# A change to a kernel

A Trainium2 kernel in raw Bass. Each change is traced through the code before it is run; then its result is given, and at the end why.

## The inputs

From the reference program:

~~~python
kernel_name = 'mk_hybrid_d1_jaxref_r4_de6e15'
~~~

The reference program's inputs, by name, type and shape:

~~~text
L0_attn_a_x: float32 [8, 512, 256]
L0_attn_a_ln1_g: float32 [256]
L0_attn_a_ln1_b: float32 [256]
L0_attn_a_ln2_g: float32 [256]
L0_attn_a_ln2_b: float32 [256]
L0_attn_a_rms_w: float32 [256]
L0_attn_a_in_proj_w: float32 [256, 512]
L0_attn_a_conv_w: float32 [256, 4]
L0_attn_a_conv_b: float32 [256]
L0_attn_a_x_proj_w: float32 [256, 96]
L0_attn_a_dt_proj_w: float32 [64, 256]
L0_attn_a_dt_proj_b: float32 [256]
L0_attn_a_A_log: float32 [256, 16]
L0_attn_a_D_param: float32 [256]
L0_attn_a_out_proj_w: float32 [256, 256]
L0_attn_a_ffn_w1: float32 [256, 1024]
L0_attn_a_ffn_b1: float32 [1024]
L0_attn_a_ffn_w2: float32 [1024, 256]
L0_attn_a_ffn_b2: float32 [256]
L0_attn_b_w_att_val: float32 [16, 16, 16]
L0_attn_b_wv_w: float32 [256, 256]
L0_attn_b_wv_b: float32 [256]
L0_attn_b_out_w: float32 [256, 256]
L0_attn_b_out_b: float32 [256]
L0_ffn_wf: float32 [256, 256]
L0_ffn_uf: float32 [256, 256]
L0_ffn_bf: float32 [256]
L0_ffn_wi: float32 [256, 256]
L0_ffn_ui: float32 [256, 256]
L0_ffn_bi: float32 [256]
L0_ffn_wc: float32 [256, 256]
L0_ffn_uc: float32 [256, 256]
L0_ffn_bc: float32 [256]
L0_ffn_wo: float32 [256, 256]
L0_ffn_uo: float32 [256, 256]
L0_ffn_bo: float32 [256]
L0_ffn_in_c: float32 [256]
~~~

## The kernel

This version passes the check below. Parts that the changes do not touch are left out, as marked.

~~~python
import numpy as np
import concourse.bass as bass
from concourse import mybir
from contextlib import ExitStack
F32 = mybir.dt.float32
BF16 = mybir.dt.bfloat16
ALU = mybir.AluOpType
ACT = mybir.ActivationFunctionType
AXIS = mybir.AxisListType
P = 128
D = 256
NB, L = 8, 512
NT = L // P
NF = D // P
NS = 16
SG = 4
# ... lines 17 to 22 left out
NH, HD = 16, 16
HU = NH // 2
# ... lines 25 to 32 left out
ATT_ROWS = ["wv_b", "out_b", "bo"]
NUNIT = 16
UNITS = [(f, q, jj) for f in range(NF) for q in range(2) for jj in range(4)]
POOL_HC = [u for u, (f, q, jj) in enumerate(UNITS) if jj == 0 and q == 1]
QK_ROWS = {"q": [(0,), (0,), (0, 1), (1, 2)], "k": [(0, 1, 2), (0, 1), (0,)]}
NROW = 6 * HD
# ... lines 39 to 120 left out
def build(nc, t_in, out):
    ctx = ExitStack()
    with ctx:
        sem = lambda name: ctx.enter_context(nc.semaphore(name))
# ... lines 125 to 133 left out
        part_dram = [dram(f"parts{i}", (2, NF, 3, HD, HU, L), BF16) for i in range(2)]
# ... lines 135 to 137 left out
        def place(stack, name, *shape, dt=F32):
# ... lines 139 to 141 left out
            if len(shape) > 1:
                names = " ".join(f"d{i}" for i in range(len(shape)))
                v = v.rearrange(f"p ({names}) -> p {names}", **{f"d{i}": s for i, s in enumerate(shape)})
# ... lines 145 to 147 left out
        feat = lambda v: v.rearrange("p (f t) -> p f t", f=NF)
# ... lines 149 to 173 left out
        relu = [feat(v)[:, i, :] for v in (K0, G0, G1, G2) for i in range(2)]
# ... lines 175 to 194 left out
        on, oT = sb2("on", NT, HU * HD), sb2("oT", NF, L)
# ... lines 196 to 198 left out
        H0, H1, H2, H3 = (sb2(f"second{i}", NT * D) for i in range(4))
        A0, A1 = (sb2(f"attend{i}", NT * D) for i in range(2))
# ... lines 201 to 203 left out
        att_rows, cuo = sb2("att_rows", len(ATT_ROWS), D), sb2("cuo", NT, D)
        x2 = [sb2(f"x2_{i}", NT, D) for i in range(3)]
        xs = [sb2(f"xs{i}", NT, D) for i in range(2)]
        xw = [sb2(f"xw{i}", NT, D) for i in range(2)]
        A2 = sb2("attend2", NT * D)
# ... lines 209 to 211 left out
        qp = [sb3(f"qp{i}", HU, L, dt=BF16) for i in range(3)]
        kp = [sb3(f"kp{i}", HU, L, dt=BF16) for i in range(3)]
        parts = [sb3(f"parts_sb{i}", 3, NF, L, dt=BF16) for i in range(2)]
# ... lines 215 to 237 left out
        set_gate, cuo_pe, cuo_ok = sem("set_gate"), sem("cuo_pe"), sem("cuo_ok")
        c2_init, x2_in, xwo_in = sem("c2_init"), [sem(f"x2_in{i}") for i in range(2)], [sem(f"xwo_in{i}") for i in range(2)]
        xc2_ok, th2_ok, x2_ok, a_var, a_rstd, xa_ok, x2b_ok = (sem(n) for n in ("xc2_ok", "th2_ok", "x2_ok", "a_var", "a_rstd", "xa_ok", "x2b_ok"))
        m2_pe, m2_act, m2_dve, cast_ok, sub_ok, v_ok = (sem(n) for n in ("m2_pe", "m2_act", "m2_dve", "cast_ok", "sub_ok", "v_ok"))
        part_sent, qk_in = [sem(f"part_sent{i}") for i in range(4)], [sem(f"qk_in{i}") for i in range(3)]
        set_v, set_k = sem("set_v"), sem("set_k")
# ... lines 244 to 273 left out
        def sp_first(e):
# ... lines 275 to 291 left out
            def bc_load(b, q):
# ... lines 293 to 295 left out
                src = bc_dram[b % 2].rearrange("(c s q g) t -> s q c (g t)", c=2, s=SG, q=2)
                for c in range(2):
                    e.dma_start(bcb[q][:, c].rearrange("p g t -> p (g t)"),
                                src[:, q, c].unsqueeze(0).to_broadcast([EB, SG, 2 * L])).then_inc(bc_in[q], 16)
# ... lines 300 to 366 left out
        def dve_first(e, own):
# ... lines 368 to 376 left out
            def moments(src, st, m):
                for t in range(NT):
                    ins = e.bn_stats(st[:, t, :], src[:, t, :])
# ... lines 380 to 385 left out
            def front_moments(b):
# ... lines 387 to 391 left out
                e.tensor_scalar(f_rs[:, 0, :].unsqueeze(2), f_mv[:, :, 1:2], EPS, None, ALU.add)
                e.tensor_scalar(f_rs[:, 1, :].unsqueeze(2), f_mv[:, :, 1:2], 1.0 + EPS, EPS * EPS, ALU.mult, ALU.add).then_inc(f_var, 1)
            def front_square(b):
                e.wait_ge(sq_ok, b + 1)
                e.tensor_scalar(f_sq, f_sq, 1.0 / D, EPS, ALU.mult, ALU.add).then_inc(f_var, 1)
            def norm_moments(src, which, var):
                moments(src, bg_stats[which], bg_mv[which])
                e.tensor_scalar(bg_neg[which].unsqueeze(2), bg_mv[which][:, :, 0:1], -1.0, None, ALU.mult)
                e.tensor_scalar(bg_rs[which].unsqueeze(2), bg_mv[which][:, :, 1:2], EPS, None, ALU.add).then_inc(var, 1)
            def conv(b, f):
                w = lambda k: conv_half[:, f * TAPS + k:f * TAPS + k + 1]
                cv = feat(mid0)[:, f, :]
# ... lines 404 to 406 left out
                own.up(e.tensor_scalar(cv, xi_pad[:, f, TAPS - 1:], w(TAPS - 1), conv_half[:, 8 + f:9 + f], ALU.mult, ALU.add))
                for k in range(TAPS - 1):
                    e.wait_ge(own.sem, own.n)
                    ins = e.scalar_tensor_tensor(cv, xi_pad[:, f, k:k + L], w(k), cv, ALU.mult, ALU.add)
# ... lines 411 to 413 left out
            def mid_xc(b):
# ... lines 415 to 419 left out
                e.scalar_tensor_tensor(xc[b % 2], dd_out[:, :, 0, :], 1.0, feat(mid0), ALU.add, ALU.mult).then_inc(xc_ok, 1)
            def mid_sz(b):
                e.wait_ge(tanh_ok, 2 * b + 2)
                e.scalar_tensor_tensor(sz[b % 2], dd_out[:, :, 1, :], 1.0, sz[b % 2], ALU.add, ALU.mult).then_inc(sz_ok, 1)
            def mid_soft(b):
                ln, w_ = dd_out[:, :, 0, :], dd_out[:, :, 1, :]
                e.wait_ge(soft_ok, b + 1)
                own.up(e.scalar_tensor_tensor(w_, w_, 1.0, feat(mid0), ALU.subtract, ALU.subtract))
                own.up(e.tensor_tensor(ln, ln, feat(mid1), ALU.add))
                e.wait_ge(own.sem, own.n)
                e.tensor_tensor(ln, ln, w_, ALU.subtract).then_inc(d_ok, 1)
            def scan(b, u):
# ... lines 432 to 436 left out
                for g in range(2):
                    e.wait_ge(dA_ok, 2 * n + g + 1)
                    e.tensor_tensor_scan(to[:, g, :], a[:, g, :], h[:, g, :], 0.0, ALU.mult, ALU.add).then_inc(scan_ok, 1)
# ... lines 440 to 442 left out
            def gated(b, f):
# ... lines 444 to 446 left out
                own.up(e.scalar_tensor_tensor(bank(4), x, col("D", f), bank(4), ALU.mult, ALU.add))
# ... lines 448 to 450 left out
            def back_sum(b):
                e.wait_ge(xh_back_in, 16 * (b + 1))
                for u in range(2):
                    tiles = slice(2 * u, 2 * u + 2)
                    ring_done(e, "out", b, u)
                    e.tensor_tensor(xh_back[:, tiles, :], halves(ring("out", b, u)), xh_back[:, tiles, :], ALU.add).then_inc(r_dve, 1)
# ... lines 457 to 461 left out
            def back_new(b):
                e.wait_ge(xs_ok, b + 1)
                for u in range(2):
                    tiles = slice(2 * u, 2 * u + 2)
                    ring_done(e, "ffn_out", b, u)
                    e.tensor_tensor(x_back[:, tiles, :], halves(ring("ffn_out", b, u)), x_back[:, tiles, :], ALU.add).then_inc(r_dve, 1)
# ... lines 468 to 471 left out
            def gate_in(b):
                ring_out(e, "gi", b, 1)
                for f in range(NF):
                    e.wait_ge(gth_ok, 4 * b + f + 1)
                    e.scalar_tensor_tensor(feat(X1)[:, f, :], feat(X1)[:, f, :], 1.0, ring("gc", b, f), ALU.add, ALU.mult).then_inc(r_dve, 1)
            def gate_state(b):
# ... lines 478 to 481 left out
                for f in range(NF):
                    e.wait_ge(gth_ok, 4 * b + 4)
                    e.scalar_tensor_tensor(c_state[:, f, :], ring("gf", b, f), 1.0, c_state[:, f, :], ALU.add, ALU.mult).then_inc(r_dve, 1)
                ring_out(e, "gf", b, 1)
                e.scalar_tensor_tensor(c_state, c_state, 0.5, feat(X1), ALU.mult, ALU.add).then_inc(c_new, 1)
# ... lines 487 to 521 left out
        def act_first(e, own):
# ... lines 523 to 549 left out
            def front_turned(b):
                for f in range(NF):
                    ring_done(e, "fturn", b, f)
                    e.activation(feat(T1)[:, f, :], ring("fturn", b, f), ACT.Copy, scale=col("rms_w", f)).then_inc(r_act, 1)
# ... lines 554 to 565 left out
            def mid_th(b):
# ... lines 567 to 569 left out
                e.activation(dd_out[:, :, 0, :], feat(mid0), ACT.Tanh).then_inc(tanh_ok, 1)
# ... lines 571 to 578 left out
            def mid_dt(b):
                for f in range(NF):
                    ring_done(e, "dt", b, f)
                    e.activation(feat(mid0)[:, f, :], ring("dt", b, f), ACT.Abs, bias=col("dt_b", f))
                    e.activation(feat(mid1)[:, f, :], ring("dt", b, f), ACT.Relu, bias=col("dt_b", f)).then_inc(r_act, 1)
            def mid_soft(b):
# ... lines 585 to 588 left out
                own.up(e.activation(dd_out[:, :, 1, :], feat(mid0), ACT.Identity, bias=1.0))
# ... lines 590 to 604 left out
            def apply(src, dst, which, done):
                for t in range(NT):
                    ins = e.activation(dst[:, t, :], src[:, t, :], ACT.Identity, scale=bg_rs[which][:, t:t + 1], bias=bg_nb[which][:, t:t + 1])
# ... lines 608 to 613 left out
            def back_turned(b):
                for f in range(NF):
                    ring_done(e, "bturn", b, f)
                    e.activation(feat(K1)[:, f, :], ring("bturn", b, f), ACT.Identity, scale=col("ln2_g", f),
# ... lines 618 to 627 left out
            def gate_turned(b):
                for f in range(NF):
                    ring_done(e, "gturn", b, f)
                    e.activation(feat(X0)[:, f, :], ring("gturn", b, f), ACT.Copy).then_inc(r_act, 1)
# ... lines 632 to 635 left out
            def gate_i(b):
                for f in range(NF):
                    ring_done(e, "gi", b, f)
                    e.activation(feat(X1)[:, f, :], ring("gi", b, f), ACT.Tanh, bias=half_bias[:, 2 + f:3 + f], scale=0.5).then_inc(r_act, 1)
# ... lines 640 to 700 left out
        def pool_first(e, own):
# ... lines 702 to 707 left out
            for f in range(NF):
                e.wait_ge(c_init, 1)
                e.tensor_scalar(c_state[:, f, :], c_state[:, f, :], in_c2[:, f:f + 1], None, ALU.add).then_inc(c_init, 1)
# ... lines 711 to 723 left out
            def front_scale(b):
# ... lines 725 to 727 left out
                e.tensor_tensor(tok(T0), tok(T0), over_tiles(row("ln1_b")), ALU.add).then_inc(h_ok, 1)
                e.wait_ge(h_ok, b + 1)
                e.wait_ge(xn_ok, b + 1)
                e.tensor_tensor(x_front, x_front, tok(T0), ALU.add).then_inc(xh_ok, 1)
# ... lines 732 to 749 left out
            def back_residual(b):
                e.wait_ge(x_back_in, 16 * (b + 1))
                own.up(e.tensor_tensor(x_back, x_back, over_tiles(row("ffn_b2")), ALU.add))
                e.wait_ge(own.sem, own.n)
                ring_out(e, "out", b, 1)
                e.tensor_tensor(x_back, x_back, xh_back, ALU.add).then_inc(xs_ok, 1)
# ... lines 756 to 786 left out
        def pe_first(e):
            e.wait_ge(w_small, 64)
            def turn(src, f, to):
                for t in range(NT):
                    ins = e.transpose(to[:, t * P:(t + 1) * P], src[:, t, f * P:(f + 1) * P], ident)
                return ins
            def product(to, terms):
                for k, (l, r) in enumerate(terms):
# ... lines 795 to 800 left out
            def turned(name, b, src):
                for f in range(NF):
                    ring_free(e, name, b, f)
                    turn(tok(src), f, ring(name, b, f)).then_inc(r_pe, 1)
# ... lines 805 to 807 left out
            def mid_in(b, name, part):
# ... lines 809 to 811 left out
                for f in range(NF):
                    ring_free(e, name, b, f)
                    w = slice(part * D + f * P, part * D + (f + 1) * P)
                    product(ring(name, b, f), [(w_in[:, k, w], feat(T1)[:, k, :]) for k in range(NF)]).then_inc(r_pe, 1)
# ... lines 816 to 843 left out
            def back_first(b, c):
# ... lines 845 to 850 left out
                product(ring(name, b, k), [(w1[:, j, c * P:(c + 1) * P], feat(K1)[:, j, :]) for j in range(NF)]).then_inc(r_pe, 1)
# ... lines 852 to 861 left out
            def gate_xwo(b):
# ... lines 863 to 865 left out
                for u in range(2):
                    ring_free(e, "xwo", b, u)
                    token_product(ring("xwo", b, u), u, feat(X0), wo).then_inc(r_pe, 1)
            def gate_one(b, name, g):
# ... lines 870 to 874 left out
                for f in range(NF):
                    ring_free(e, name, b, f)
                    w = slice(g * D + f * P, g * D + (f + 1) * P)
                    product(ring(name, b, f), [(wx[:, j, w], feat(X0)[:, j, :]) for j in range(NF)]
# ... lines 879 to 889 left out
                    gate_xwo(i - 2)
                    gate_one(i - 2, "gi", 1)
                if mid:
                    mid_in(i + 1, "z", 1)
                if back:
                    back_turn(i - 1)
                if mid:
                    mid_xp(i + 1)
                if s:
                    sums(i, 0)
                if back:
                    for c in range(4):
                        back_first(i - 1, c)
                if mid:
                    mid_dt(i + 1)
                if back:
                    for c in range(4, 8):
                        back_first(i - 1, c)
                if s:
                    sums(i, 1)
                if gate:
                    gate_one(i - 2, "gc", 2)
                if back:
                    back_second(i - 1, 0)
                if s:
                    sums(i, 2)
                if back:
                    back_second(i - 1, 1)
                if gate:
                    gate_one(i - 2, "gf", 0)
                if front_:
                    front(i + 2)
        PLACE, WHO = second_uses()
        misc = lambda name: bank(2 + PLACE[name] % 3)
        def misc_done(e, name):
            e.wait_ge(m2_pe, PLACE[name] + 1)
        def misc_out(e, name):
            k = PLACE[name]
            if WHO[k] == "act":
                e.wait_ge(m2_act, WHO[:k + 1].count("act"))
            else:
                e.wait_ge(m2_dve, WHO[:k + 1].count("dve"))
        def misc_free(e, name):
            k = PLACE[name] - 3
            if k >= 0:
                if WHO[k] == "act":
                    e.wait_ge(m2_act, WHO[:k + 1].count("act"))
                else:
                    e.wait_ge(m2_dve, WHO[:k + 1].count("dve"))
        def scores_at(p, s):
            u, n = (p + 1, 16 + s) if s < 16 else (p + 2, s - 16)
            return (u, n) if 0 <= u < NU else None
        def sp_second(e):
            e.wait_ge(yT_ok, 2 * NB)
            e.wait_ge(xh_sent[(NB - 1) % 4], 16 * ((NB - 1) // 4 + 1))
            e.dma_start(w_v, kn(t_in["w_v"])).then_inc(w_att, 16)
            e.dma_start(att_rows, t_in["att_rows"].partition_broadcast(P)).then_inc(w_att, 16)
            e.dma_start(w_o, kn(t_in["w_o"])).then_inc(w_att, 16)
            e.dma_start(w_q, t_in["w_q"].rearrange("p (f m) -> p f m", f=NF)).then_inc(w_att, 16)
            def x_load(b):
                i = b % 2
                if b >= 2:
                    e.wait_ge(x2_ok, b - 1)
                e.wait_ge(x1_sent[i], 16 * (b // 2 + 1))
                e.dma_start(xs[i], rows_of(x1_dram[b])).then_inc(x2_in[i], 16)
                e.wait_ge(xwo1_sent[i], 16 * (b // 2 + 1))
                e.dma_start(xw[i], rows_of(xwo1_dram[b])).then_inc(xwo_in[i], 16)
            def send(b, n, c):
                i = b % 2
                if b >= 2:
                    for u in (2 * b - 4, 2 * b - 3):
                        e.wait_ge(qk_in[u % 3], 112 * (u // 3 + 1))
                k = 2 if n == 0 else 0
                if c == 0:
                    e.wait_ge(cast_ok, 4 * b + k + 1)
                elif c == 1:
                    e.wait_ge(cast_ok, 4 * b + k + 2)
                else:
                    e.wait_ge(sub_ok, 4 * b + k + 2)
                for f in range(NF):
# ... lines 970 to 980 stand in the diff
                        e.dma_start(dst[block], part_dram[b % 2][n, f, cs[0]:cs[-1] + 1].rearrange("c e h t -> (c e) h t")
                                    ).then_inc(qk_in[s], 16)
                        r = block.stop
            x_load(0)
            x_load(1)
            for p in range(-3, NU + 2):
                b, odd = p // 2, p % 2
                if 0 <= p + 2 < NU:
                    fetch(p + 2)
                if odd and b + 2 < NB:
                    if b + 3 < NB and b + 3 >= 2:
                        x_load(b + 3)
                    for c in range(3):
                        send(b + 2, 1, c)
                if not odd and 0 <= b - 1 < NB:
                    misc_out(e, ("o", b - 1, 1))
                    e.dma_start(rows_of(x3_dram[b - 1]), x2[(b - 1) % 3]).then_inc(x3_sent[(b - 1) % 2], 16)
                if 0 <= p + 1 < NU:
                    u = p + 1
                    e.wait_ge(nm_ok, u + 1)
                    if u >= 2:
                        e.wait_ge(nm_in[(u - 2) % 3], 16 * ((u - 2) // 3 + 1))
                    e.dma_start(max_dram[u % 2].rearrange("c r t -> r c t"), nm_parts[0:NSC]).then_inc(nm_sent, 16)
                    e.wait_ge(nm_sent, 16 * (u + 1))
                    if u >= 3:
                        e.wait_ge(st_pe, NSC * (u - 2))
                    e.dma_start(qp[u % 3][NROW:NROW + 3, :, :],
                                max_dram[u % 2].rearrange("c (h r) t -> c h (r t)", h=HU)).then_inc(nm_in[u % 3], 16)
                if odd and b + 2 < NB:
                    for c in range(3):
                        send(b + 2, 0, c)
                if not odd and 0 <= b - 1 < NB:
                    misc_out(e, ("xwo", b - 1, 1))
                    e.dma_start(rows_of(xwo2_dram[b - 1]), tok(H2)).then_inc(xwo2_sent[(b - 1) % 2], 16)
            e.wait_ge(pv_pe, 8 * NU)
            e.wait_ge(x2_ok, NB)
            for b in range(NB):
                e.wait_ge(x3_sent[b % 2], 16 * (b // 2 + 1))
                e.dma_start(out_x[b], rows_of(x3_dram[b])).then_inc(out_in[b], 16)
                e.wait_ge(xwo2_sent[b % 2], 16 * (b // 2 + 1))
                e.dma_start(out_xwo[b], rows_of(xwo2_dram[b])).then_inc(out_in[b], 16)
            for b in range(NB):
                e.wait_ge(out_ok, b + 1)
                e.dma_start(out[b].rearrange("(t p) d -> p t d", p=P), out_x[b]).then_inc(out_sent[b % 2], 16)
            for i in range(2):
# ... lines 1026 to 1033 stand in the diff
                e.tensor_tensor(cuo[:, 2 * u:2 * u + 2, :], halves(bank(5 + u)), att_rows[:, 2, :].unsqueeze(1).to_broadcast([P, 2, D]),
                                ALU.add).then_inc(cuo_ok, 1)
            for i in range(2):
                e.wait_ge(x1_sent[i], 16 * NB // 2)
                e.wait_ge(xwo1_sent[i], 16 * NB // 2)
            def spread(src, which, var):
                for t in range(NT):
                    ins = e.bn_stats(stats[which][:, t, :], src[:, t, :])
                own.up(ins)
                e.wait_ge(own.sem, own.n)
                for t in range(NT):
                    ins = e.bn_aggr(mv[which][:, t, :], stats[which][:, t, :])
                own.up(ins)
                e.wait_ge(own.sem, own.n)
                e.tensor_scalar(rstd[which].unsqueeze(2), mv[which][:, :, 1:2], EPS, None, ALU.add).then_inc(var, 1)
            def apply(src, dst, which):
                for t in range(NT):
                    ins = e.tensor_scalar(dst[:, t, :], src[:, t, :], mv[which][:, t, 0:1], rstd[which][:, t:t + 1],
                                          ALU.subtract, ALU.mult)
                return ins
            used = Count(max_dve)
            def top(p, s):
                u, n = scores_at(p, s)
                e.wait_ge(max_pe, used.n + 1)
                if n == 0 and u >= 2:
                    e.wait_ge(nm_ok, u - 1)
                used.up(e.tensor_reduce(mx[u % 2][:, n:n + 1], bank(used.n % 2), AXIS.X, ALU.max))
            def minus(u):
                e.wait_ge(max_pe, used.n + 1)
                if u > 0:
                    e.wait_ge(nm_sent, 16 * u)
                used.up(e.tensor_scalar(nm[0:NSC, :], bank(used.n % 2)[0:NSC, 0:P], -1.0, None, ALU.mult))
                e.wait_ge(used.sem, used.n)
                own.up(e.tensor_copy(nm_parts[0:NSC, 0, :], nm[0:NSC, :]))
            def minus_part(u, c):
                e.wait_ge(own.sem, own.n)
                own.up(e.tensor_tensor(nm[0:NSC, :], nm[0:NSC, :], nm_parts[0:NSC, c - 1, :], ALU.subtract))
                e.wait_ge(own.sem, own.n)
                ins = e.tensor_copy(nm_parts[0:NSC, c, :], nm[0:NSC, :])
                if c == 2:
                    ins.then_inc(nm_ok, 1)
                else:
                    own.up(ins)
            def values_out(u, q):
                e.wait_ge(pv_pe, 8 * u + 4 * q + 4)
                if u >= 2 and q == 0:
                    misc_done(e, ("ends", u - 2, 1))
                e.tensor_copy(ot[u % 2][:, q, :], bank(7)).then_inc(ot_ok, 1)
            def divide(u):
                for k in range(2):
                    misc_done(e, ("ends", u, k))
                    p5 = misc(("ends", u, k)).rearrange("p (t h e) -> p t h e", t=2, e=VW)
                    own.up(e.reciprocal(rden[:, 2 * k:2 * k + 2, :].unsqueeze(3), p5[:, :, :, HD:HD + 1]))
                    e.wait_ge(own.sem, own.n)
                    if u > 0:
                        misc_done(e, ("on", u - 1))
                    for t in (2 * k, 2 * k + 1):
                        ins = e.tensor_tensor(on[:, t, :].rearrange("p (h e) -> p h e", e=HD), p5[:, t % 2, :, 0:HD],
                                              rden[:, t, :].unsqueeze(2).to_broadcast([P, HU, HD]), ALU.mult)
                    ins.then_inc(m2_dve, 1)
            def x3_add(b, k):
                if k == 0:
                    e.wait_ge(x2b_ok, b + 1)
                tiles = slice(2 * k, 2 * k + 2)
                misc_done(e, ("o", b, k))
                ins = e.tensor_tensor(x2[b % 3][:, tiles, :], halves(misc(("o", b, k))), x2[b % 3][:, tiles, :], ALU.add)
                ins.then_inc(m2_dve, 1)
            def x3_stats(b):
                misc_out(e, ("o", b, 1))
                spread(x2[b % 3], 1, g_var)
            def x3_apply(b):
                e.wait_ge(g_rstd, b + 1)
# ... lines 1106 to 1111 stand in the diff
            def front_apply(b):
                e.wait_ge(a_rstd, b + 1)
                if b > 0:
# ... lines 1115 to 1121 stand in the diff
                    misc_out(e, ("q", b, 1))
                else:
                    e.wait_ge(sub_ok, 4 * b + (1 if n else 3))
                if c == 0 and b > 0:
                    e.wait_ge(part_sent[2 * n + (b - 1) % 2], 96 * ((b - 1) // 2 + 1))
                e.tensor_copy(parts[n][:, c, :, :], src).then_inc(cast_ok, 1)
            def v_add(b, k):
                if b == 0 and k == 0:
                    e.wait_ge(set_v, 4)
                    e.wait_ge(w_att, 64)
                if b >= 2 and k == 0:
                    e.wait_ge(pv_pe, 8 * (2 * b - 2))
                misc_done(e, ("v", b, k))
                ps = halves(misc(("v", b, k)))
                for t in (2 * k, 2 * k + 1):
                    ins = e.tensor_tensor(v_sb[b % 2][:, t, :, 0:HD], ps[:, t % 2, :].rearrange("p (h e) -> p h e", e=HD),
                                          att_rows[:, 0, :].rearrange("p (h e) -> p h e", e=HD), ALU.add)
                ins.then_inc(m2_dve, 1)
            def gate_p(b):
                misc_out(e, ("gc", b, 1))
                e.scalar_tensor_tensor(H0, H0, 1.0, H3, ALU.add, ALU.mult).then_inc(p2_ok, 1)
            def gate_sum(b):
                misc_out(e, ("gf", b, 1))
                if b == 0:
                    e.wait_ge(c2_init, 1 + NF)
                else:
                    e.wait_ge(c2_new, b)
                own.up(e.scalar_tensor_tensor(feat(H3), feat(H3), 1.0, c_state, ALU.add, ALU.mult))
                e.wait_ge(own.sem, own.n)
                e.wait_ge(p2_ok, b + 1)
                e.scalar_tensor_tensor(c_state, feat(H3), 0.5, feat(H0), ALU.mult, ALU.add).then_inc(c2_new, 1)
            for p in range(-3, NU + 2):
                b, odd = p // 2, p % 2
                end, front, gate = 0 <= p - 1 < NU, odd and b + 2 < NB, 0 <= b - 1 < NB
                for s in range(NSC):
                    if scores_at(p, s):
                        top(p, s)
# ... lines 1159 to 1164 stand in the diff
                    if s == 6 and end:
                        divide(p - 1)
                    if s == 10 and front:
                        cast(b + 2, 1, 0)
                    if s == 12 and not odd and end:
                        x3_add(b - 1, 0)
                    if s == 13 and front:
                        cast(b + 2, 1, 1)
                    if s == 14 and not odd and end:
                        x3_add(b - 1, 1)
# ... lines 1175 to 1180 stand in the diff
                        minus(p + 1)
                    if 0 <= p + 1 < NU and s in (18, 19):
                        minus_part(p + 1, s - 17)
                    if s == 18 and not odd and 0 <= b + 1 < NB:
                        v_add(b + 1, 1)
                    if s == 18 and not odd and gate:
# ... lines 1187 to 1192 stand in the diff
                        gate_p(b - 1)
                    if s == 31 and odd and gate:
                        gate_sum(b - 1)
            for u in range(2):
                e.wait_ge(cuo_pe, 3 + u)
                e.tensor_tensor(cuo[:, 2 * u:2 * u + 2, :], halves(bank(2 + u)), att_rows[:, 2, :].unsqueeze(1).to_broadcast([P, 2, D]),
                                ALU.add).then_inc(cuo_ok, 1)
            def out_sum(b):
                e.wait_ge(out_in[b], 32)
                if b == 0:
                    e.wait_ge(cuo_ok, 4)
                e.tensor_tensor(out_xwo[b], out_xwo[b], cuo, ALU.add).then_inc(out_dve, 1)
            def out_add(b):
                e.wait_ge(out_tanh, b + 1)
                e.tensor_tensor(out_x[b], out_x[b], out_xwo[b], ALU.add).then_inc(out_ok, 1)
            out_sum(0)
            out_sum(1)
            for b in range(NB):
                if b + 2 < NB and (b + 2) % 3 != 2:
                    out_sum(b + 2)
                out_add(b)
        def act_second(e, own):
            for i in range(2):
                e.wait_ge(x1_sent[i], 16 * NB // 2)
                e.wait_ge(xwo1_sent[i], 16 * NB // 2)
            e.wait_ge(c_new, NB)
            def weigh(p, s):
                n = NSC * p + s
                e.wait_ge(st_pe, n + 1)
                if n >= NPW:
                    e.wait_ge(pv_pe, (n - NPW) // 4 + 1)
                e.activation(pw[n % NPW], bank(5 + n % 2), ACT.Exp, scale=HD ** -0.5).then_inc(exp_ok, 1)
            def front_tanh(b):
                e.wait_ge(xc2_ok, b + 1)
                e.activation(xw[b % 2], xw[b % 2], ACT.Tanh).then_inc(th2_ok, 1)
            def front_turned(b):
                if b > 0:
                    misc_done(e, ("v", b - 1, 1))
                    e.wait_ge(sub_ok, 4 * (b - 1) + 1)
                for f in range(NF):
                    misc_done(e, ("turn", b, f))
                    e.activation(feat(A1)[:, f, :], misc(("turn", b, f)), ACT.Copy).then_inc(m2_act, 1)
            def front_q(b):
                if b > 0:
                    e.wait_ge(sub_ok, 4 * (b - 1) + 3)
                for f in range(NF):
                    misc_done(e, ("q", b, f))
                    e.activation(feat(A2)[:, f, :], misc(("q", b, f)), ACT.Copy).then_inc(m2_act, 1)
            def on_out(u):
                misc_done(e, ("on", u))
                if u >= 2:
                    misc_done(e, ("o", u // 2 - 1, 1))
                e.activation(oT[:, u % 2, :], misc(("on", u)), ACT.Copy).then_inc(m2_act, 1)
            def gate_turned(b):
                for f in range(NF):
                    misc_done(e, ("gturn", b, f))
                    e.activation(feat(H1)[:, f, :], misc(("gturn", b, f)), ACT.Copy).then_inc(m2_act, 1)
            def gate_xwo(b):
                if b > 0:
                    e.wait_ge(xwo2_sent[(b - 1) % 2], 16 * ((b - 1) // 2 + 1))
                for k in range(2):
                    misc_done(e, ("xwo", b, k))
                    e.activation(tok(H2)[:, 2 * k:2 * k + 2, :], halves(misc(("xwo", b, k))), ACT.Copy).then_inc(m2_act, 1)
            def gate_act(b, f, name, dst, scale, bias):
                misc_done(e, (name, b, f))
                if name == "gf":
                    e.wait_ge(p2_ok, b + 1)
                if name == "gc" and b > 0:
                    e.wait_ge(c2_new, b)
                e.activation(feat(dst)[:, f, :], misc((name, b, f)), ACT.Tanh, bias=bias(f), scale=scale).then_inc(m2_act, 1)
            bias_i, bias_c, bias_f = lambda f: half_bias[:, 2 + f:3 + f], lambda f: col("bc", f), lambda f: half_bias[:, f:f + 1]
            for p in range(-3, NU + 2):
                b, odd = p // 2, p % 2
                end, front, gate = 0 <= p - 1 < NU, odd and b + 2 < NB, 0 <= b - 1 < NB
                for s in range(NSC):
                    if 0 <= p < NU:
                        weigh(p, s)
                    if s == 0 and front:
                        front_tanh(b + 2)
                    if s == 3 and odd and gate:
                        gate_act(b - 1, 1, "gi", H0, 0.5, bias_i)
                    if s == 8 and front:
                        front_turned(b + 2)
                    if s == 9 and end:
                        on_out(p - 1)
                    if s == 12 and front:
                        front_q(b + 2)
                    if s in (17, 21) and odd and gate:
                        gate_act(b - 1, (s - 17) // 4, "gc", H3, 1.0, bias_c)
                    if s == 22 and not odd and gate:
                        gate_turned(b - 1)
                    if s == 27 and not odd and gate:
                        gate_xwo(b - 1)
                    if s in (26, 30) and odd and gate:
                        gate_act(b - 1, (s - 26) // 4, "gf", H3, 0.5, bias_f)
                    if s == 31 and not odd and gate:
                        gate_act(b - 1, 0, "gi", H0, 0.5, bias_i)
            for b in range(NB):
                if b % 3 == 2:
                    e.wait_ge(out_pool, b // 3 + 1)
                else:
                    e.wait_ge(out_dve, b + 1 - (b + 1) // 3)
                e.activation(out_xwo[b], out_xwo[b], ACT.Tanh).then_inc(out_tanh, 1)
        def pool_second(e, own):
            e.wait_ge(yT_ok, 2 * NB)
            for i in range(2):
                e.memset(v_sb[i], 0.0).then_inc(set_v, 1)
# ... lines 1300 to 1305 stand in the diff
                e.memset(c_state, 0.0).then_inc(c2_init, 1)
                for f in range(NF):
                    e.wait_ge(c2_init, 1)
                    e.tensor_scalar(c_state[:, f, :], c_state[:, f, :], in_c2[:, f:f + 1], None, ALU.add).then_inc(c2_init, 1)
            def power(which, var, n, done):
# ... lines 1311 to 1316 stand in the diff
                e.wait_ge(x2_in[b % 2], 16 * (b // 2 + 1))
                if b >= 3:
                    e.wait_ge(xr2_ok, b - 2)
                    e.wait_ge(x3_sent[(b - 3) % 2], 16 * ((b - 3) // 2 + 1))
                e.tensor_tensor(x2[b % 3], xs[b % 2], xw[b % 2], ALU.add).then_inc(x2_ok, 1)
            def front_bias(b):
                e.wait_ge(xa_ok, b + 1)
                e.tensor_tensor(x2[b % 3], x2[b % 3], over_tiles(att_rows[:, 1, :]), ALU.add).then_inc(x2b_ok, 1)
            def sub(b, n, c):
                if c == 1:
                    e.wait_ge(cast_ok, 4 * b + (1 if n else 3))
                    if n:
                        misc_done(e, ("turn", b, 1))
                    else:
                        e.wait_ge(sub_ok, 4 * b + 2)
                    e.tensor_tensor(feat(A0), feat(A1 if n else A2), parts[n][:, 0, :, :], ALU.subtract).then_inc(sub_ok, 1)
                else:
                    e.wait_ge(cast_ok, 4 * b + (2 if n else 4))
                    e.tensor_tensor(parts[n][:, 2, :, :], feat(A0), parts[n][:, 1, :, :], ALU.subtract).then_inc(sub_ok, 1)
            for p in range(-3, NU + 2):
# ... lines 1337 to 1349 stand in the diff
                    power(1, g_var, b, g_rstd)
            for b in range(2, NB, 3):
                e.wait_ge(out_in[b], 32)
                e.wait_ge(cuo_ok, 4)
                e.tensor_tensor(out_xwo[b], out_xwo[b], cuo, ALU.add).then_inc(out_pool, 1)
        def pe_second(e):
            def turn(src, f, to):
                for t in range(NT):
                    ins = e.transpose(to[:, t * P:(t + 1) * P], src[:, t, f * P:(f + 1) * P], ident)
                return ins
            def product(to, terms):
                for k, (l, r) in enumerate(terms):
                    ins = e.matmul(to, l, r, start=k == 0, stop=k == len(terms) - 1)
                return ins
            def token_product(to, u, lhsT, rhs):
                for t in (2 * u, 2 * u + 1):
                    ins = product(halves(to)[:, t % 2, :], [(lhsT[:, k, t * P:(t + 1) * P], rhs[:, k, :]) for k in range(NF)])
                return ins
            def final_state(banks):
                for u in range(2):
                    token_product(bank(banks[u]), u, c_state, uo).then_inc(cuo_pe, 1)
            e.wait_ge(c_new, NB)
            final_state((5, 6))
            e.wait_ge(set_k, 3)
            e.wait_ge(w_att, 64)
            used = Count(max_pe)
            def score(p, s):
                u, n = scores_at(p, s)
                h, t = divmod(n, NT)
                if n == 0:
                    e.wait_ge(qk_in[u % 3], 112 * (u // 3 + 1))
                if used.n >= 2:
                    e.wait_ge(max_dve, used.n - 1)
                used.up(e.matmul(bank(used.n % 2), qp[u % 3][0:NROW, h, t * P:(t + 1) * P], kp[u % 3][0:NROW, h, :], start=True, stop=True))
            def max_turn(u):
                e.wait_ge(max_dve, used.n - 1 if u + 1 < NU else used.n)
                used.up(e.transpose(bank(used.n % 2)[0:NSC, 0:P], mx[u % 2], ident))
            def shifted(u, s):
                n = NSC * u + s
                q, kt, h = s // 16, s // 4 % 4, s // 16 * 4 + s % 4
                if s == 0:
                    e.wait_ge(nm_in[u % 3], 16 * (u // 3 + 1))
                if n >= 2:
                    e.wait_ge(exp_ok, n - 1)
                else:
                    e.wait_ge(cuo_ok, 2)
                e.matmul(bank(5 + n % 2), kp[u % 3][0:NROW + 3, h, kt * P:(kt + 1) * P], qp[u % 3][0:NROW + 3, h, :],
                         start=True, stop=True).then_inc(st_pe, 1)
            def values(u, g):
                b, f, q, kt = u // 2, u % 2, g // 4, g % 4
                e.wait_ge(exp_ok, NSC * u + 4 * g + 4)
                if g == 0:
                    misc_out(e, ("v", b, 1))
                if kt == 0 and 2 * u + q > 0:
                    e.wait_ge(ot_ok, 2 * u + q)
                for hh in range(4):
                    ins = e.matmul(bank(7)[hh * VW:(hh + 1) * VW, :], v_sb[b % 2][:, kt, f * HU + q * 4 + hh, :],
                                   pw[(NSC * u + 4 * g + hh) % NPW], start=kt == 0, stop=kt == NT - 1)
                ins.then_inc(pv_pe, 1)
            def end_turn(u, k):
                e.wait_ge(ot_ok, 2 * u + 2)
                misc_free(e, ("ends", u, k))
                for t in (2 * k, 2 * k + 1):
                    for q in range(2):
                        at = (t % 2 * 2 + q) * P
                        ins = e.transpose(misc(("ends", u, k))[:, at:at + P], ot[u % 2][:, q, t * P:(t + 1) * P], ident)
                ins.then_inc(m2_pe, 1)
            def end_on(u):
                misc_out(e, ("ends", u, 1))
                misc_free(e, ("on", u))
                for t in range(NT):
                    ins = e.transpose(misc(("on", u))[:, t * P:(t + 1) * P], on[:, t, :], ident)
                ins.then_inc(m2_pe, 1)
            def token_tile(name, b, t, lhsT, rhs):
                k = t // 2
                if t % 2 == 0:
                    misc_free(e, (name, b, k))
                ins = product(halves(misc((name, b, k)))[:, t % 2, :], [(lhsT[:, j, t * P:(t + 1) * P], rhs[:, j, :]) for j in range(NF)])
                if t % 2 == 1:
                    ins.then_inc(m2_pe, 1)
# ... lines 1430 to 1433 left out
            def front_turn(b, f):
                e.wait_ge(xa_ok, b + 1)
                misc_free(e, ("turn", b, f))
                turn(tok(A0), f, misc(("turn", b, f))).then_inc(m2_pe, 1)
            def front_q(b, f):
                misc_out(e, ("turn", b, 1))
                misc_free(e, ("q", b, f))
                product(misc(("q", b, f)), [(w_q[:, f, :], feat(A1)[:, f, :])]).then_inc(m2_pe, 1)
            def gate_turn(b, f):
                e.wait_ge(xr2_ok, b + 1)
                misc_free(e, ("gturn", b, f))
                turn(tok(H0), f, misc(("gturn", b, f))).then_inc(m2_pe, 1)
            def gate_xwo(b, t):
                if t == 0:
                    misc_out(e, ("gturn", b, 1))
                token_tile("xwo", b, t, feat(H1), wo)
            def gate_term(b, name, g, f, k):
# ... lines 1451 to 1457 left out
                l, r = (wx[:, k, w], feat(H1)[:, k, :]) if k < 2 else (uh[:, k - 2, w], c_state[:, k - 2, :])
# ... lines 1459 to 1461 left out
            for p in range(-3, NU + 2):
                b, odd = p // 2, p % 2
                end, front, gate = 0 <= p - 1 < NU, odd and b + 2 < NB, 0 <= b - 1 < NB
                for s in range(NSC):
# ... lines 1466 to 1489 left out
                    if 15 <= s < 19 and not odd and 0 <= b + 1 < NB:
                        token_tile("v", b + 1, s - 15, feat(A1), w_v)
# ... lines 1492 to 1566 left out
~~~

## The check

Each version is built for the chip and then run in the instruction-level simulator with its race detector on. The run must end, and the outputs must be finite and agree with the reference within bounds. A version can fail by a data race, a semaphore race, a deadlock, NaN or inf, wrong values, a read of memory that it has not written, or a refusal by the build. The simulator fills memory that was never written with NaN and refuses most reads of bytes that still belong to an earlier tile. The race detector takes semaphore waits and drains, with what follows from them, as order. Queue order serves between TensorE's matmuls and transposes, except in the row-tile case below; on another engine it does not order a compute instruction's write after an earlier compute instruction's read, whatever the distance. It also counts as data races, when nothing orders them, two engines on one PSUM bank and 32-partition quadrant, reads included; two matmuls from different row tiles of one tiling mode into one bank and quadrant; and two Pool instructions in which different Q7 cores both read or both write the same 16 partitions, the cores being counted from each operand's start partition. A wait on an engine's compute instruction covers its earlier compute instructions. Most reads of SBUF or PSUM bytes last written under another tensor's name are refused, padding included.

## Change 1, to the kernel above

~~~diff
--- before.py
+++ after.py
@@ -970,11 +970,10 @@
                     e.dma_start(part_dram[i][n, f, c].rearrange("e h t -> h e t"), parts[n][:, c, f]).then_inc(part_sent[2 * n + i], 16)
             def fetch(u):
                 b, f, s = u // 2, u % 2, u % 3
-                for n in range(2):
-                    e.wait_ge(part_sent[2 * n + b % 2], 96 * (b // 2 + 1))
                 if u >= 3:
                     e.wait_ge(st_pe, NSC * (u - 2))
-                for n, (name, dst) in enumerate([("q", qp[s]), ("k", kp[s])]):
+                for n, name, dst in ((1, "k", kp[s]), (0, "q", qp[s])):
+                    e.wait_ge(part_sent[2 * n + b % 2], 96 * (b // 2 + 1))
                     r = 0
                     for cs in QK_ROWS[name]:
                         block = slice(r, r + len(cs) * HD)
@@ -1026,8 +1025,6 @@
                 e.wait_ge(out_sent[i], 16 * NB // 2)
         def dve_second(e, own):
             e.wait_ge(yT_ok, 2 * NB)
-            for i in range(3):
-                e.memset(kp[i][NROW:NROW + 3], 1.0).then_inc(set_k, 1)
             e.wait_ge(w_att, 64)
             for u in range(2):
                 e.wait_ge(cuo_pe, u + 1)
@@ -1106,6 +1103,21 @@
                 if b > 0:
                     e.wait_ge(c2_new, b)
                 apply(x2[b % 3], tok(H0), 1).then_inc(xr2_ok, 1)
+            def first_x2():
+                e.wait_ge(cuo_ok, 2)
+                e.wait_ge(xwo_in[0], 16)
+                e.tensor_tensor(xw[0], xw[0], cuo, ALU.add).then_inc(xc2_ok, 1)
+                e.wait_ge(th2_ok, 1)
+                e.wait_ge(x2_in[0], 16)
+                e.tensor_tensor(x2[0], xs[0], xw[0], ALU.add).then_inc(x2_ok, 1)
+            def first_sub(c):
+                if c == 1:
+                    e.wait_ge(cast_ok, 3)
+                    e.wait_ge(sub_ok, 2)
+                    e.tensor_tensor(feat(H0), feat(A2), parts[0][:, 0, :, :], ALU.subtract).then_inc(sub_ok, 1)
+                else:
+                    e.wait_ge(cast_ok, 4)
+                    e.tensor_tensor(parts[0][:, 2, :, :], feat(H0), parts[0][:, 1, :, :], ALU.subtract).then_inc(sub_ok, 1)
             def front_stats(b):
                 e.wait_ge(x2_ok, b + 1)
                 spread(x2[b % 3], 0, a_var)
@@ -1115,7 +1127,10 @@
                     e.wait_ge(sub_ok, 4 * b)
                 apply(x2[b % 3], tok(A0), 0).then_inc(xa_ok, 1)
             def cast(b, n, c):
-                src = feat(A0) if c else feat(A1 if n else A2)
+                if c:
+                    src = feat(H0) if b == 0 and n == 0 else feat(A0)
+                else:
+                    src = feat(A1 if n else A2)
                 if c == 0 and n == 1:
                     misc_out(e, ("turn", b, 1))
                 elif c == 0:
@@ -1159,6 +1174,8 @@
                     if s == 3 and end:
                         values_out(p - 1, 1)
                     if s == 1 and front:
+                        if b + 2 == 0:
+                            first_x2()
                         front_stats(b + 2)
                     if s == 5 and front:
                         front_apply(b + 2)
@@ -1175,6 +1192,8 @@
                         x3_stats(b - 1)
                     if s == 14 and front:
                         cast(b + 2, 0, 0)
+                        if b + 2 == 0:
+                            first_sub(1)
                     if s == 16 and not odd and 0 <= b + 1 < NB:
                         v_add(b + 1, 0)
                     if 0 <= p + 1 < NU and s == 17:
@@ -1187,6 +1206,8 @@
                         x3_apply(b - 1)
                     if s == 18 and front:
                         cast(b + 2, 0, 1)
+                        if b + 2 == 0:
+                            first_sub(2)
                     if s == 20 and 0 <= p < NU:
                         values_out(p, 0)
                     if s == 23 and odd and gate:
@@ -1300,6 +1321,12 @@
             for i in range(2):
                 e.wait_ge(set_v, i + 1)
                 e.memset(v_sb[i][:, :, :, HD:HD + 1], 1.0).then_inc(set_v, 1)
+            e.wait_ge(set_v, 4)
+            for i in range(3):
+                if i > 0:
+                    e.wait_ge(set_k, i)
+                e.memset(kp[i][NROW:NROW + 3], 1.0).then_inc(set_k, 1)
+            e.wait_ge(set_k, 3)
             e.wait_ge(w_att, 64)
             e.wait_ge(cuo_ok, 2)
             def restart():
@@ -1311,6 +1338,8 @@
                 e.wait_ge(var, n)
                 e.tensor_tensor(rstd[which], rstd[which], neg_half[:, 0:NT], ALU.pow).then_inc(done, 1)
             def front_x2(b):
+                if b == 1:
+                    e.wait_ge(sub_ok, 4)
                 e.wait_ge(xwo_in[b % 2], 16 * (b // 2 + 1))
                 e.tensor_tensor(xw[b % 2], xw[b % 2], cuo, ALU.add).then_inc(xc2_ok, 1)
                 e.wait_ge(th2_ok, b + 1)
@@ -1337,13 +1366,18 @@
                 b, odd = p // 2, p % 2
                 front, gate = odd and b + 2 < NB, not odd and 0 <= b - 1 < NB
                 if front:
-                    front_x2(b + 2)
+                    if b + 2 > 0:
+                        front_x2(b + 2)
                     power(0, a_var, b + 3, a_rstd)
-                    front_bias(b + 2)
+                    if b + 2 > 0:
+                        front_bias(b + 2)
                     sub(b + 2, 1, 1)
                     sub(b + 2, 1, 2)
-                    sub(b + 2, 0, 1)
-                    sub(b + 2, 0, 2)
+                    if b + 2 > 0:
+                        sub(b + 2, 0, 1)
+                        sub(b + 2, 0, 2)
+                    else:
+                        front_bias(0)
                 if p == -3:
                     restart()
                 if gate:
~~~

### Trace

1. The hunks, in diff order.
- `fetch`: the `part_sent` wait moves inside the loop, the `st_pe` wait comes first, and kp is loaded before qp.
- `dve_second` head: three memsets of kp rows 96..98 go away.
- `first_x2` and `first_sub` are new on Vector. They touch xw[0], xs[0], cuo, x2[0], H0, A2 and parts[0], and raise semaphores xc2_ok, x2_ok and sub_ok.
- `cast`: H0 is the source for b=0, n=0, c=1.
- Vector loop calls: s=1, 14 and 18, only when b+2==0.
- `pool_second` head: the kp memsets with set_k arrive.
- `front_x2`: b=1 waits sub_ok 4.
- Pool loop: at b+2=0 it skips front_x2 and the n=0 subs, and front_bias(0) moves last.

2. `fetch` counts. q has 4 row groups and k has 3, so a fetch adds 7*16 = 112 to `qk_in[s]`, as every wait expects. For u=0, `part_sent[2] >= 96` guards k and `part_sent[0] >= 96` guards q. Each `send` adds 16 for each f, so three c values give 96. Both sends were issued at p=-3 and fetch(0) comes at p=-2, so SP waits on DMAs it has already issued. For u=3, `st_pe >= 32` still precedes both loads, and shifted(0) follows score(0) on PE, so kp[0] and qp[0] are free. For u=15, b=7, the waits are 96*4 on part_sent[3] and [1], the totals after b=1,3,5,7. No k load reads n=0 data, since the source is `part_dram[b % 2][n, ...]` with n=1.

3. Could `qk_in` now be met by different increments? In send(b), the wait for u=2b-4 shares a semaphore with fetch(2b-1), issued earlier. That fetch starts with `st_pe >= NSC*(2b-3)`, which implies score(2b-4) had passed its 112-count wait. The earlier total is complete before new increments begin.

4. kp memsets on Pool. `e.wait_ge(set_v, 4)` comes first: two memsets give 1 and 2, and the two column memsets give 3 and 4. The v_sb memsets cover 128 partitions, where core 6 writes 96..111. The kp memsets start at 96, where core 0, counted from the operand's start, writes. The Trainium skill (GPSIMD reference) says consecutive Pool instructions do not order the cores, so a wait is needed, and set_v 4 is that wait. The three kp memsets are chained by `wait_ge(set_k, i)`, and `wait_ge(set_k, 3)` stands before any later full-width Pool instruction. PE waits set_k 3 before its first score, and set_k still reaches 3. DMA writes kp only in rows 0..95, so rows 96..98 are not shared with fetch.

5. Are the kp bytes free of first-phase data when Pool writes? The old writer and Pool both start after `yT_ok >= 2*NB`. The placement lines are left out, so aliasing with a buffer used later by Vector cannot be excluded from print. Pool already writes v_sb after this same wait. Nothing printed shows a fault.

6. `first_x2` at p=-3 (b=-2, odd=1, front). At s=0 no top exists, since u would be -2. Vector waits cuo_ok 2, its own completed increments, which also orders the read of cuo. xwo_in[0] >= 16 comes from x_load(0). The add raises xc2_ok to 1. ScalarE's first work is front_tanh(0), which raises th2_ok to 1. Vector then waits x2_in[0] and writes x2[0], giving x2_ok=1. ScalarE's entry waits (x1_sent, xwo1_sent, c_new) do not depend on this phase, so there is no cycle. `spread` starts after `x2_ok >= 1`, so the same-engine read-after-write is covered.

7. Two engines now increment xc2_ok, x2_ok and sub_ok. Can they meet out of order? Pool's next increments of xc2_ok and x2_ok are in front_x2(1), after `wait_ge(sub_ok, 4)`. sub_ok 4 is reached only by first_sub(2), after first_x2 on Vector. x_load(2) refills xs[0] and xw[0] after `x2_ok >= 1`, by which time th2 and the adds have finished. Its xwo_in[0] increment to 32 therefore follows the wait for 16.

8. sub_ok trip for b=0. Pool sub(0,1,1) waits cast_ok 1 and gives 1. Vector cast(0,1,1) at s=13 needs 1 and gives cast_ok 2. Pool sub(0,1,2) gives 2. Vector cast(0,0,0) at s=14 gives cast_ok 3. first_sub(1) waits cast_ok 3 and sub_ok 2, writes H0 and gives 3. cast(0,0,1) at s=18 waits 4*0+3=3, reads H0 and gives cast_ok 4. first_sub(2) waits 4 and gives sub_ok 4. SP's send(0,1,2) wants 2 and send(0,0,2) wants 4. Each needed value has a source not behind its own wait. For b=1 Pool restarts at 5, as `4*b+1` expects.

9. H0 ownership. It holds NT*D = 1024 fp32, equal to NF*L = 1024, so the `feat` view is fully written before cast reads it under the same name. Are first-phase users of those bytes finished? Vector has seen cuo_pe 2 (PE past its phase and c_new), th2_ok (ScalarE's phase), sub_ok 2 (Pool's phase) and x2_in[0], which SP issues after xh_sent, besides x1_sent and xwo1_sent. The printed waits give wide coverage.

10. The next write of H0 is x3_apply(0) at p=2, on Vector, after Vector reads in first_sub(2). Queue order would not suffice. `front_apply(1)` at p=-1 executes `e.wait_ge(sub_ok, 4 * b)` = 4, covering that read and the earlier cast. Closed.

11. Other reuse. A0 is overwritten by front_apply(1). Its readers were cast(0,1,1), covered by Vector's wait on cast_ok 3, and Pool sub(0,1,2), covered by sub_ok. A2 is rewritten by ScalarE front_q(1) after `sub_ok >= 3`, which follows first_sub(1) and cast(0,0,0). parts[0][:,0] is rewritten at b=1 after sub_ok 4 and part_sent[0] >= 96. Its DMA read and its Vector read are both over.

12. front_bias(0) moved behind the n=1 subs. It waits xa_ok 1, already reached at s=5, so stats and apply on x2[0] are done. x3_add(0,0) at p=2 waits `x2b_ok >= 1`. `restart()` follows it, as before, with PE's c_state reads covered by cuo_ok 2. For b=0, sub(0,1,1) no longer inherits the xa_ok wait from front_bias. It writes A0 after `misc_done(("turn", 0, 1))`, and PE's turn waits xa_ok itself.

13. Legality and values. The new operations are Vector tensor_tensor on SBUF with 128 partitions. The fp32-minus-bf16 form matches Pool's sub, and H0 - parts[.,1] matches A0 - parts[.,1]. m2_dve and m2_act counts are untouched, so WHO and PLACE hold.

14. Weighing. No printed access is left unordered, and no counter total changes. The riskiest new access is the H0 scratch on Vector, closed by `e.wait_ge(sub_ok, 4 * b)` in front_apply(1). The kp memset under left-out placement is the remaining uncertainty. The forecast is a pass.

Verdict before the run: it passes the check (chance of passing: 85 in 100).

### Result

The version passed the check. It also gave the right result on a Trainium2 chip.

## Why change 1 passed

A near version failed with a data race:

~~~text
RaceCondition: Serialization hazard (Pool instruction with Q7 core 0 writing SBUF partitions 96-111 then Pool instruction with Q7 core 6 writing SBUF partitions 96-111): the earlier instruction is Pool instruction #265 and engine Pool is only synchronized with Pool instructions through #264 when the current instruction issues; two Q7 cores both reading, or both writing, the same 16 SBUF partitions at the same time can corrupt data and hang the Pool engine (seen on trn2 hardware). Make the Pool engine wait for the earlier instruction's completion before it issues the current one.
Earlier instruction:
[cut]
~~~

From that version to this one:

~~~diff
--- before.py
+++ after.py
@@ -1327,4 +1327,5 @@
                     e.wait_ge(set_k, i)
                 e.memset(kp[i][NROW:NROW + 3], 1.0).then_inc(set_k, 1)
+            e.wait_ge(set_k, 3)
             e.wait_ge(w_att, 64)
             e.wait_ge(cuo_ok, 2)
~~~

The weakest place is the end of the `kp` memset loop in `pool_second`. Each `e.memset(kp[i][NROW:NROW + 3], 1.0)` starts at partition 96, and the message counts Q7 core 0 as the writer of partitions 96-111. A full-width Pool instruction uses core 6 there. The loop's `wait_ge(set_k, i)` covers only the memsets before the current one. The third has no wait behind it until `e.wait_ge(set_k, 3)`.

The near version differs by exactly that line. Its message says Pool was synchronized only through #264 when #265 was still open, which fits two memsets covered and the third not. The later instruction is cut from the message. It is likely the full-width `pow` of `power(0, a_var, b + 3, a_rstd)`, the next Pool compute at `p == -3`. Its `a_var` wait does not help, because Vector never waits on `set_k`. PE does wait for `set_k` 3, but nothing in the path to `a_var` passes through that wait.

At the front of the loop, `e.wait_ge(set_v, 4)` does the same job after the full-width `v_sb` memsets.

The deciding rule comes from the message, and the GPSIMD page agrees that consecutive Pool instructions are no barrier between cores. In the kernel before the change, Vector wrote these rows, so no Pool cores were involved.

The trace in hindsight. Step 4 decided it: it named core 6 against core 0 on 96..111 and closed both ends with `set_v` 4 and `wait_ge(set_k, 3)`, the line that the near version lacks. Step 11 lists A0's readers without PE's `front_turn`; that read is covered, since `sub(0, 1, 1)` first waits `misc_done(("turn", 0, 1))`. Step 5 rested on left-out placement lines, and step 9 on "wide coverage" of first-phase users. The pass settles both doubts for the simulator, and the chip run gave the right result. Step 14 ranked the H0 scratch as riskiest, while the near run shows the Pool memsets were at least as exposed.

To carry over. When a partial-partition instruction starting above partition 0 moves onto Pool, check for a completion wait or an explicit drain both before it and after the last one, wherever another Pool instruction reaches the same 16 partitions from another start partition and both read or both write them.
